# A change to a kernel

A Trainium2 kernel in raw Bass. Each change is traced through the code before it is run; then its result is given, and at the end why.

## The inputs

From the reference program:

~~~python
kernel_name = 'mk_gnn_resnorm_d2_gnn_r8_28f723'
~~~

The reference program's inputs, by name, type and shape:

~~~text
x: float32 [6250, 128]
src: int32 [100000]
dst: int32 [100000]
edge_weight: float32 [100000]
L0_gnn_W1: float32 [128, 128]
L0_gnn_b1: float32 [128]
L0_gnn_W2: float32 [256, 128]
L0_gnn_b2: float32 [128]
L0_gnn_W3: float32 [128, 128]
L0_gnn_b3: float32 [128]
L1_gnn_W: float32 [128, 128]
L1_gnn_b: float32 [128]
~~~

## The kernel

This version passes the check below. Parts that the changes do not touch are left out, as marked.

~~~python
import concourse.bass as bass
from concourse import mybir
from contextlib import ExitStack
P = 128
D = 128
N = 6250
E = 100000
H = -(-N // P)
NP = P * H
HX = -(-H // 4) * 4
GT = 4
GE = GT * P
TA = 2 * GT
PA = 98
T = PA * TA
EP = T * P
G = T // GT
# ... lines 18 to 31 stand in the diff
F32 = mybir.dt.float32
I32 = mybir.dt.int32
U8 = mybir.dt.uint8
U16 = mybir.dt.uint16
def gnn_kernel(nc, x, src, dst, edge_weight, W1, b1, W2, b2, W3, b3, WL, bL, out):
    ds = bass.ds
    IOA = bass.IndirectOffsetOnAxis
    with ExitStack() as ctx:
        def sb(name, shape, dt=F32):
            return ctx.enter_context(nc.sbuf_tensor(name, shape, dt))
        def psum(name, shape):
            return ctx.enter_context(nc.psum_tensor(name, shape, F32))
        def sem(name):
            return ctx.enter_context(nc.semaphore(name))
        def dram(name, shape, dt=F32):
            return nc.dram_tensor(name, shape, dt, kind="Internal").ap()
        q_tab = dram("q_tab", [NP, D])
        c_tab = dram("c_tab", [CROWS + NP, D])
# ... lines 50 to 56 stand in the diff
        ident = sb("ident", [P, P])
# ... lines 58 to 63 stand in the diff
        spare = sb("spare", [P, H])
        trash = sb("trash", [P, 1])
        zeros = sb("zeros", [P, CROWS * D // P // ZP])
        w1 = sb("w1", [P, D])
        w2 = sb("w2", [P, 2, D])
        wpq = sb("wpq", [P, 2, D])
        w3 = sb("w3", [P, D])
        wl = sb("wl", [P, D])
        wlT = sb("wlT", [P, D])
        bias = sb("bias", [P, 3])
        bl_bc = sb("bl_bc", [P, D])
        dst_i = sb("dst_i", [PA, EPA], I32)
        src_i = sb("src_i", [PA, EPA], I32)
        w_a = sb("w_a", [PA, EPA])
        dst_f = sb("dst_f", [PA, EPA])
        src_f = sb("src_f", [PA, EPA])
        prev_i = sb("prev_i", [PA, 1], I32)
        prev_f = sb("prev_f", [PA, 1])
        cont = sb("cont", [PA, EPA])
        cid = sb("cid", [PA, EPA])
        cid_off = sb("cid_off", [PA, 1])
        base_f = sb("base_f", [PA, TA])
        base_i = sb("base_i", [PA, TA], I32)
        rel = sb("rel", [PA, EPA])
        opens = rel
        rel_u8 = sb("rel_u8", [PA, EPA], U8)
# ... lines 90 to 104 stand in the diff
        res = q_sb
# ... lines 106 to 122 stand in the diff
        rstd = sb("rstd", [P, H])
        eps = sb("eps", [P, 1])
        src_idx = sb("src_idx", [P, UN, GT], I32)
        row_bc = sb("row_bc", [P, UN, 2 * GE], U8)
        win = sb("win", [P, UN, GT, D])
        qg = sb("qg", [P, UN, GT, D])
        oh = sb("oh", [P, 2, GE])
        junk = sb("junk", [P, GT, P])
        dup = sb("dup", [P, GT])
        move = sb("move", [P, GT])
        m1 = sb("m1", [P, 2, GE])
        m2 = sb("m2", [P, 2, GE])
        run = sb("run", [P, 2, GE])
# ... lines 136 to 141 stand in the diff
        s_ps = psum("s_ps", [P, 2, GE])
        by_col = lambda a: a[:, :, :].rearrange("p a (b d) -> p (a b) d", d=D)
# ... lines 144 to 163 stand in the diff
        idx_done = sem("idx_done")
        row_ld = [sem(f"row_ld{s}") for s in range(UN)]
        win_ld = [sem(f"win_ld{s}") for s in range(UN)]
        q_ld = [sem(f"q_ld{s}") for s in range(UN)]
        oh_done, m1_done, relu1, z_done, relu2, run_done, t_done, run_ev = map(
            sem, ("oh_done", "m1_done", "relu1", "z_done", "relu2", "run_done", "t_done", "run_ev"))
        run_st = [sem(f"run_st{s}") for s in range(UN)]
        dup_done, move_done = sem("dup_done"), sem("move_done")
        seg_ld = [sem(f"seg_ld{k}") for k in range(CH)]
        x1_sum, var_done, std_done, x1_done = map(sem, ("x1_sum", "var_done", "std_done", "x1_done"))
        res_done, res_st = sem("res_done"), sem("res_st")
        x1T_done, x1T_sb, y_done, y_sb, y_scat = map(sem, ("x1T_done", "x1T_sb", "y_done", "y_sb", "y_scat"))
        row2_ld = [sem(f"row2_ld{s}") for s in range(UN)]
        win2_ld = [sem(f"win2_ld{s}") for s in range(UN)]
        sel_done, mt_done, mt_ev, msg_done, msg_ev = map(sem, ("sel_done", "mt_done", "mt_ev", "msg_done", "msg_ev"))
        acc_add = [sem(f"acc_add{k}") for k in range(NACC)]
        acc_ld = [sem(f"acc_ld{k}") for k in range(len(acc_sb))]
        half_sum, other_half, acc_sum, var2_done, std2_done, out_done = map(
            sem, ("half_sum", "other_half", "acc_sum", "var2_done", "std2_done", "out_done"))
        out_st = [sem(f"out_st{k}") for k in range(len(acc_sb))]
# ... lines 184 to 187 left out
        def i_of(i, r):
            return i + r // UN
        def runs(i, r):
            return not isinstance(i, int) or 0 <= UN * i + r < G
# ... lines 192 to 239 stand in the diff
                    pool.wait_ge(m1_done, grp(i, r - UN) + 1)
                pool.sem_inc(pool_waited, 1)
                for j in range(GT):
                    pool.indirect_dma_start(qg[:, r, j, :], None, q_tab[:, :],
                                            IOA(ap=src_idx[:, r, j:j + 1], axis=0)).then_inc(q_ld[r], 16)
            for r in range(UN):
                gather(0, r)
            with pool.Fori(1, IT) as i:
# ... lines 248 to 251 left out
            for h in range(H):
                pool.indirect_dma_start(rows[:, h, :], None, seg_tab[:, :],
                                        IOA(ap=end_i[:, h:h + 1], axis=0)).then_inc(seg_ld[h // CH], 16)
            for h in range(H):
                if h % CH == 0:
                    pool.wait_ge(y_sb, h // CH + 1)
                pool.indirect_dma_start(c_tab[:, :], IOA(ap=crow_i[:, h:h + 1], axis=0), y[:, h, :], None).then_inc(y_scat, 16)
            pool.wait_ge(acc_zero, 16 * ZP * NACC)
            pool.wait_ge(res_st, 16 * CH)
            def scatter(i, r):
                pool.wait_ge(idx_done, G + 2 + grp(i, r) + 1)
                pool.wait_ge(msg_ev, grp(i, r) + 1)
                for j in range(GT):
# ... lines 265 to 267 left out
                    pool.indirect_dma_start(acc_tab[j][:, :], IOA(ap=src_idx[:, r, j:j + 1], axis=0), msg[:, r, j, :], None,
                                            compute_op=ALU.add).then_inc(acc_add[j], 16)
            for r in range(UN):
                scatter(0, r)
            with pool.Fori(1, IT) as i:
                for r in range(UN):
                    scatter(i, r)
            for c in range(CH):
                k = c % len(acc_sb)
                pool.wait_ge(acc_ld[k], 16 * NACC * (c // len(acc_sb) + 1))
                nc.gpsimd.tensor_tensor(acc_sb[k][:, 0:CH, :], acc_sb[k][:, 0:CH, :], acc_sb[k][:, CH:2 * CH, :], ALU.add).then_inc(half_sum, 1)
        @block.sync
        def _(sp):
            ev = lambda a: a[0:(PA - 1) * EPA].rearrange("(p j) -> p j", j=EPA)
            tail = lambda a: a[(PA - 1) * EPA:E].rearrange("(a j) -> a j", a=1)
            cut = 96
            sp.wait_ge(pads_set, 4)
            for a, sbuf, s in ((dst, dst_i, dst_ld), (src, src_i, src_ld), (edge_weight, w_a, w_ld)):
                sp.dma_start(sbuf[0:cut, :], ev(a)[0:cut, :]).then_inc(s, 16)
                sp.dma_start(sbuf[cut:PA - 1, :], ev(a)[cut:PA - 1, :]).then_inc(s, 16)
# ... lines 288 to 312 stand in the diff
            def windows(i, r, sems):
                sp.sem_inc(sp_waited, 1)
                _, bases = nc.values_load_multi_w_load_instructions(
                    base_row[0:1, ds(GT * grp(i, r), GT)], engines=bass.OrderedEngineSet([mybir.EngineType.SP]), min_val=0, max_val=NP,
                    skip_runtime_bounds_check_because="a count of segments opened before a tile is below the count of nodes")
                for j, base in enumerate(bases):
                    sp.dma_start(win[:, r, j, :], c_tab[ds(base, P), :]).then_inc(sems[r], 16)
            def load0(i, r):
# ... lines 321 to 323 left out
                sp.dma_start(row_bc[:, r, :], seg_row_tab.rearrange("g a e -> g (a e)")[ds(grp(i, r), 1), :].to_broadcast([P, 2 * GE])).then_inc(row_ld[r], 16)
# ... lines 325 to 329 left out
            with sp.Fori(1, IT) as i:
# ... lines 331 to 347 left out
            with sp.Fori(1, IT) as i:
                for r in range(UN):
                    load1(i, r)
            for k in range(NACC):
                sp.wait_ge(acc_add[k], 16 * G)
            for c in range(CH):
                s = c % len(acc_sb)
                if c >= len(acc_sb):
                    sp.wait_ge(out_st[s], 16 * outs(c - len(acc_sb)))
                for k in range(NACC):
                    sp.dma_start(acc_sb[s][:, k * CH:(k + 1) * CH, :], node(acc_tab[k][0:NP, :])[:, c * CH:(c + 1) * CH, :]).then_inc(acc_ld[s], 16)
            for k in range(len(acc_sb)):
                last = max(c for c in range(CH) if c % len(acc_sb) == k)
                sp.wait_ge(out_st[k], 16 * outs(last))
        @block.scalar
        def _(act):
            for sbuf, a in ((w1[:], W1), (w2[:], W2.rearrange("(k p) d -> p k d", p=P)), (w3[:], W3), (wl[:], WL),
                            (bias[:, 0:1], b1.rearrange("(p a) -> p a", a=1)), (bias[:, 1:2], b2.rearrange("(p a) -> p a", a=1)),
# ... lines 366 to 388 stand in the diff
                if old(i, r - 2):
                    act.wait_ge(z_done, grp(i, r - 2) + 1)
                nc.scalar.activation(m1[:, s, :], m1_ps[:, s, :], ACT.Relu, bias=bias[:, 1:2]).then_inc(relu1, 1)
            def relu_2(i, r):
# ... lines 393 to 396 left out
                nc.scalar.activation(m2[:, s, :], z_ps[:, s, :], ACT.Relu, bias=bias[:, 2:3]).then_inc(relu2, 1)
            def store(i, r):
# ... lines 399 to 401 left out
                nc.scalar.activation(run_e[:, r % UN, :, :], t_ps[:, r % 2, :].rearrange("p (t d) -> p t d", d=D), ACT.Copy).then_inc(run_ev, 1)
                act.wait_ge(run_ev, grp(i, r) + 1)
                act.dma_start(seg_tab.rearrange("(g t e) d -> g e t d", e=P, t=GT)[ds(grp(i, r), 1)].rearrange("a e t d -> (a e) t d"),
                              run_e[:, r % UN, :, :]).then_inc(run_st[r % UN], 16)
            def step0(i, r):
                for part, lag in ((relu_1, 0), (relu_2, 1), (store, 3)):
                    if runs(i, r - lag):
                        part(i, r - lag)
# ... lines 410 to 416 left out
            def root(c, var, done):
                act.wait_ge(var, c + 1)
                cols = slice(c * CH, (c + 1) * CH)
                nc.scalar.activation(std[:, cols], mv[:, cols, 1], ACT.Sqrt, bias=eps[:]).then_inc(done, 1)
            for c in range(CH + 2):
# ... lines 422 to 428 left out
                if c >= 2:
                    act.wait_ge(y_done, c - 1)
                    nc.scalar.activation(y[:, (c - 2) * CH:(c - 1) * CH, :], y_ps[c % 2][:, 0:CH, :], ACT.Copy).then_inc(y_sb, 1)
            def mix_ev(i, r):
# ... lines 433 to 436 left out
                nc.scalar.activation(m1[:, s, :], m1_ps[:, s, :], ACT.Copy).then_inc(mt_ev, 1)
            def message_ev(i, r):
# ... lines 439 to 443 left out
                nc.scalar.activation(msg[:, r % UN, :, :], z_ps[:, s, :].rearrange("p (t d) -> p t d", d=D), ACT.Copy).then_inc(msg_ev, 1)
# ... lines 445 to 448 left out
                    message_ev(i, r - 1)
            for r in range(UN):
                step1(0, r)
            with act.Fori(1, IT) as i:
# ... lines 453 to 472 stand in the diff
            def link(ins):
                chain[0] += 1
                ins.then_inc(dve_own, 1)
# ... lines 476 to 502 stand in the diff
            cidv = cid[:, :].rearrange("p (k e) -> p k e", e=P)
            V.tensor_copy(base_i[:], cidv[:, :, 0])
            link(V.tensor_copy(base_f[:], cidv[:, :, 0]))
# ... lines 506 to 548 stand in the diff
                s = r % 2
                dve.wait_ge(row_ld[r % UN], 16 * (i + 1))
                if old(i, r - 2):
                    dve.wait_ge(m1_done, grp(i, r - 2) + 1)
                V.tensor_scalar(oh[:, s, :], row_bc[:, r % UN, 0:GE], iota_p[:], None, ALU.is_equal).then_inc(oh_done, 1)
            def scan(i, r):
# ... lines 555 to 559 left out
                if old(i, r - 1):
                    dve.wait_ge(run_done, grp(i, r))
                    first = run[:, 1 - s, GE - 1:GE]
                V.tensor_tensor_scan(run[:, s, :], row_bc[:, r % UN, GE:2 * GE], m2[:, s, :], first, ALU.mult, ALU.max).then_inc(run_done, 1)
# ... lines 564 to 580 left out
            def moments(c, v, done):
                for h in range(CH):
                    last = V.bn_stats(part[:, h, :], v[:, h, :])
                link(last)
                for h in range(CH):
                    last = V.bn_aggr(mv[:, c * CH + h, :], part[:, h, :])
                last.then_inc(done, 1)
            def normalise(c, v, rooted, done):
                cols = slice(c * CH, (c + 1) * CH)
                dve.wait_ge(rooted, c + 1)
                link(V.reciprocal(rstd[:, cols], std[:, cols]))
                for h in range(CH):
                    n = c * CH + h
                    last = V.tensor_scalar(v[:, h, :], v[:, h, :], mv[:, n, 0:1], rstd[:, n:n + 1], ALU.subtract, ALU.mult)
                last.then_inc(done, 1)
            for c in range(CH + 1):
                if c < CH:
                    dve.wait_ge(seg_ld[c], 16 * CH)
                    for h in range(c * CH, (c + 1) * CH):
                        last = V.scalar_tensor_tensor(x1[:, h, :], rows[:, h, :], full[:, h:h + 1], x_sb[:, h, :], ALU.mult, ALU.add)
# ... lines 601 to 608 left out
            def selections(i, r):
# ... lines 610 to 617 left out
                for j in range(GT):
                    row, col = tile_src(j)
                    last = V.tensor_scalar(sel[:, s, j * P:(j + 1) * P], row, col, w_t[:, ds(GT * grp(i, r) + j, 1)], ALU.is_equal, ALU.mult)
# ... lines 621 to 623 left out
                for j in range(GT):
                    row, col = tile_src(j)
                    last = V.scalar_tensor_tensor(junk[:, j, :], row, col, before[:], ALU.is_equal, ALU.mult, accum_out=dup[:, j:j + 1])
                last.then_inc(dup_done, 1)
            def accumulator_rows(i, r):
# ... lines 629 to 634 left out
                V.tensor_tensor(src_idx[:, r, :], move[:], src_t[:, ds(GT * grp(i, r), GT)], ALU.add).then_inc(idx_done, 1)
# ... lines 636 to 640 left out
            with dve.Fori(1, IT) as i:
                for r in range(UN):
                    step1(i, r)
            for c in range(CH + 1):
                if c < CH:
                    k = c % len(acc_sb)
                    a = acc_sb[k]
                    dve.wait_ge(acc_ld[k], 16 * NACC * (c // len(acc_sb) + 1))
                    V.tensor_tensor(a[:, 2 * CH:3 * CH, :], a[:, 2 * CH:3 * CH, :], a[:, 3 * CH:4 * CH, :], ALU.add).then_inc(other_half, 1)
                    dve.wait_ge(half_sum, c + 1)
                    dve.wait_ge(other_half, c + 1)
                    V.tensor_tensor(a[:, 0:CH, :], a[:, 0:CH, :], a[:, 2 * CH:3 * CH, :], ALU.add).then_inc(acc_sum, 1)
                    dve.wait_ge(acc_sum, c + 1)
                    moments(c, a[:, 0:CH, :], var2_done)
                if c >= 1:
                    normalise(c - 1, acc_sb[(c - 1) % len(acc_sb)][:, 0:CH, :], std2_done, out_done)
# ... lines 657 to 698 stand in the diff
                pe.wait_ge(win_ld[r], 16 * GT * (i + 1))
                pe.wait_ge(oh_done, grp(i, r) + 1)
                if old(i, r - 2):
                    pe.wait_ge(relu1, grp(i, r - 2) + 1)
                for j in range(GT):
                    c = slice(j * P, (j + 1) * P)
                    mm(m1_ps[:, s, c], lhsT=qg[:, r, j, :], rhs=ident[:], start=True, stop=False)
                    last = mm(m1_ps[:, s, c], lhsT=win[:, r, j, :], rhs=oh[:, s, c], start=False, stop=True)
                last.then_inc(m1_done, 1)
            def second(i, r):
# ... lines 709 to 712 left out
                mm(z_ps[:, s, :], lhsT=w3[:], rhs=m1[:, s, :], start=True, stop=True).then_inc(z_done, 1)
            def by_edge(i, r):
# ... lines 715 to 718 left out
                for j in range(GT):
                    c = slice(j * P, (j + 1) * P)
                    last = nc.tensor.transpose(t_ps[:, s, c], run[:, s, c], ident[:])
                last.then_inc(t_done, 1)
            def step0(i, r):
                for part, lag in ((gathered, 0), (second, 1), (by_edge, 3)):
                    if runs(i, r - lag):
                        part(i, r - lag)
            for r in range(UN):
                step0(0, r)
            with pe.Fori(1, IT) as i:
                for r in range(UN):
# ... lines 731 to 736 stand in the diff
                    if c >= 2:
                        pe.wait_ge(x1T_sb, c - 1)
                    for h in range(CH):
                        last = nc.tensor.transpose(x1T_ps[c % 2][:, h, :], x1[:, c * CH + h, :], ident[:])
                    last.then_inc(x1T_done, 1)
                if c >= 1:
# ... lines 743 to 745 left out
                    for h in range(CH):
                        last = mm(y_ps[(c - 1) % 2][:, h, :], lhsT=x1T[(c - 1) % 2][:, h, :], rhs=wlT[:], start=True, stop=True)
                    last.then_inc(y_done, 1)
            def mix(i, r):
# ... lines 750 to 753 left out
                for j in range(GT):
                    c = slice(j * P, (j + 1) * P)
                    last = mm(m1_ps[:, s, c], lhsT=oh[:, s, c], rhs=sel[:, s, c], start=True, stop=True)
                last.then_inc(mt_done, 1)
            def message(i, r):
# ... lines 759 to 763 left out
                for j in range(GT):
                    c = slice(j * P, (j + 1) * P)
                    last = mm(z_ps[:, s, c], lhsT=m1[:, s, c], rhs=win[:, r % UN, j, :], start=True, stop=True)
# ... lines 767 to 794 left out
~~~

## The check

Each version is built for the chip and then run in the instruction-level simulator with its race detector on. The run must end, and the outputs must be finite and agree with the reference within bounds. A version can fail by a data race, a semaphore race, a deadlock, NaN or inf, wrong values, a read of memory that it has not written, or a refusal by the build. The simulator fills memory that was never written with NaN and refuses most reads of bytes that still belong to an earlier tile.

## Change 1, to the kernel above

~~~diff
--- before.py
+++ after.py
@@ -18,14 +18,17 @@
 UN = 4
 IT = G // UN
 EPA = TA * P
-LASTN = N - (P - 1) * H
+LASTN = N - (H - 1) * P
 LASTE = E - (PA - 1) * EPA
 CH = 7
+CN = CH * P
+XL = 16
 CROWS = NP + P
 NACC = GT
 ZP = 5
 EPS = 1e-5
-assert H == CH * CH and G % UN == 0 and 0 < LASTE <= EPA and 0 < LASTN <= H
+WEIGHTS, CONSTS = 8, 13
+assert H == CH * CH and G % UN == 0 and 0 < LASTE <= EPA and 0 < LASTN <= P
 ALU = mybir.AluOpType
 ACT = mybir.ActivationFunctionType
 AX_X = mybir.AxisListType.X
@@ -50,7 +53,6 @@
         seg_tab = dram("seg_tab", [EP, D])
         acc_tab = [dram(f"acc_tab{k}", [CROWS, D]) for k in range(NACC)]
         dst_tab = dram("dst_tab", [T, P])
-        last_tab = dram("last_tab", [1, T])
         base_tab = dram("base_tab", [1, T], I32)
         seg_row_tab = dram("seg_row_tab", [G, 2, GE], U8)
         src_row_tab = dram("src_row_tab", [G, GE], U16)
@@ -58,6 +60,10 @@
         before = sb("before", [P, P])
         after = sb("after", [P, P])
         shift = sb("shift", [P, P])
+        corner = sb("corner", [P, P])
+        ones = sb("ones", [P, P])
+        iota_n = sb("iota_n", [P, CN])
+        chunk_at = sb("chunk_at", [P, CH])
         iota_p = sb("iota_p", [P, 1])
         iota_f = sb("iota_f", [P, P])
         node_id = sb("node_id", [P, H])
@@ -90,15 +96,18 @@
         cont_u8 = sb("cont_u8", [PA, EPA], U8)
         src_u16 = sb("src_u16", [PA, EPA], U16)
         base_row = sb("base_row", [1, T], I32)
-        last_bc = sb("last_bc", [P, T])
+        lasts = sb("lasts", [PA, TA + 1])
+        prev_c = sb("prev_c", [PA, CH])
+        last_c = sb("last_c", [PA, CH])
         src_t = sb("src_t", [P, T])
         src_ti = sb("src_ti", [P, T + 2 * GT], I32)
         rel_t = sb("rel_t", [P, T])
         w_t = sb("w_t", [P, T])
         to_trash = sb("to_trash", [P, T])
         x_sb = sb("x_sb", [P, HX, D])
-        p_sb = sb("p_sb", [P, HX, D])
-        q_sb = sb("q_sb", [P, HX, D])
+        pq_cols = sb("pq_cols", [P, HX, 2, D])
+        p_sb = pq_cols[:, :, 0, :]
+        q_sb = pq_cols[:, :, 1, :]
         rows = q_sb
         x1 = p_sb
         y = x_sb
@@ -106,17 +115,17 @@
         acc_sb = [x_sb, q_sb, p_sb]
         tile_of = sb("tile_of", [P, H])
         tile_i = sb("tile_i", [P, H], I32)
-        start = sb("start", [P, H])
-        end = sb("end", [P, H])
+        tile_less = sb("tile_less", [P, 2, CH, TA])
+        tile_in = sb("tile_in", [P, H])
+        below = sb("below", [P, H])
+        start = sb("start", [P, H + 1])
         full = sb("full", [P, H])
         seg = sb("seg", [P, H])
-        seg_off = sb("seg_off", [P, 1])
+        col_full = sb("col_full", [P, H])
+        col_off = sb("col_off", [P, H])
         crow_i = sb("crow_i", [P, H], I32)
         end_i = sb("end_i", [P, H], I32)
         tmp_h = sb("tmp_h", [P, H])
-        tmp_t = sb("tmp_t", [P, T])
-        xT = sb("xT", [P, GE])
-        hT = sb("hT", [P, GE])
         part = sb("part", [P, CH, 6])
         mv = sb("mv", [P, H, 2])
         std = sb("std", [P, H])
@@ -136,6 +145,11 @@
         run_e = sb("run_e", [P, UN, GT, D])
         sel = m2
         msg = run_e
+        halves = lambda a: a[:, :, :, :].rearrange("p (s a) b d -> p s (a b d)", s=2)
+        above = halves(run_e)
+        node_oh = halves(win)
+        xT = oh
+        hT = qg[:, 0:2, :, :].rearrange("p a t d -> p a (t d)")
         m1_ps = psum("m1_ps", [P, 2, GE])
         z_ps = psum("z_ps", [P, 2, GE])
         t_ps = psum("t_ps", [P, 2, GE])
@@ -144,20 +158,26 @@
         x1T_ps = [by_col(m1_ps), by_col(t_ps)]
         y_ps = [by_col(z_ps), by_col(s_ps)]
         x1T = [by_col(m1), by_col(m2)]
+        edge_rows = [by_col(m1), by_col(m2), by_col(run)]
+        lasts_v = lambda c: s_ps[:, 1, c * CH * (TA + 1):(c + 1) * CH * (TA + 1)].rearrange("p (h k) -> p h k", k=TA + 1)
+        in_col_ps, col_full_ps, end_ps = (s_ps[:, 1, a:a + H] for a in (0, 64, H * (TA + 1)))
+        pq_ps_v = t_ps[:, :, :].rearrange("p a (b k d) -> p a b k d", b=2, d=D)
         pads_set = sem("pads_set")
-        dst_ld, src_ld, w_ld, x_ld, wt_ld = map(sem, ("dst_ld", "src_ld", "w_ld", "x_ld", "wt_ld"))
+        dst_ld, src_ld, w_ld, wt_ld = map(sem, ("dst_ld", "src_ld", "w_ld", "wt_ld"))
+        x_ld = [sem(f"x_ld{k}") for k in range(-(-H // XL))]
         zeros_set, c_zero, acc_zero = map(sem, ("zeros_set", "c_zero", "acc_zero"))
         consts_a, consts = sem("consts_a"), sem("consts")
         dve_own, counted = sem("dve_own"), sem("counted")
         pool_waited, sp_waited = sem("pool_waited"), sem("sp_waited")
         opens_done, cid_sum = sem("opens_done"), sem("cid_sum")
         tabs_ready, dst_st, tabs_st = sem("tabs_ready"), sem("dst_st"), sem("tabs_st")
-        back_ld, base_ld = sem("back_ld"), sem("base_ld")
-        tr_in, tr_out, tr_copied = sem("tr_in"), sem("tr_out"), sem("tr_copied")
-        wpq_done, x_cols = sem("wpq_done"), sem("x_cols")
+        base_ld = sem("base_ld")
+        src_ready, tr_out, tr_copied = sem("src_ready"), sem("tr_out"), sem("tr_copied")
+        wpq_done, wlT_ps, wlT_done = sem("wpq_done"), sem("wlT_ps"), sem("wlT_done")
         xT_ps, xT_sb, hT_ps, hT_sb, pq_ps, pq_sb = map(sem, ("xT_ps", "xT_sb", "hT_ps", "hT_sb", "pq_ps", "pq_sb"))
         q_st = sem("q_st")
-        tile_found, tile_rows = sem("tile_found"), sem("tile_rows")
+        node_oh_done, lasts_ps, tile_found = sem("node_oh_done"), sem("lasts_ps"), sem("tile_found")
+        tile_rows = [sem(f"tile_rows{k}") for k in range(len(edge_rows))]
         start_done, start_next = sem("start_done"), sem("start_next")
         full_done, full_sum = sem("full_done"), sem("full_sum")
         node_rows, p_scat = sem("node_rows"), sem("p_scat")
@@ -192,48 +212,55 @@
         def old(i, r):
             return not isinstance(i, int) or UN * i + r >= 0
         def outs(c):
-            return sum(2 + (d * CH < LASTN) for d in range(c % len(acc_sb), c + 1, len(acc_sb)))
-        node = lambda a: a.rearrange("(p h) d -> p h d", p=P)
+            return sum(1 + (d == CH - 1) for d in range(c % len(acc_sb), c + 1, len(acc_sb)))
+        node = lambda a: a.rearrange("(h p) d -> p h d", p=P)
         block = ctx.enter_context(nc.Block())
         @block.gpsimd
         def _(pool):
-            nc.gpsimd.memset(zeros[:], 0.0).then_inc(zeros_set, 1)
+            nc.gpsimd.memset(ident[:], 0.0).then_inc(consts_a, 1)
+            nc.gpsimd.memset(shift[:], 0.0).then_inc(consts_a, 1)
+            nc.gpsimd.memset(corner[:], 0.0).then_inc(consts_a, 1)
+            nc.gpsimd.memset(ones[:], 1.0).then_inc(consts_a, 1)
             nc.gpsimd.memset(eps[:], EPS).then_inc(consts_a, 1)
-            nc.gpsimd.memset(ident[:], 0.0).then_inc(consts_a, 1)
-            nc.gpsimd.memset(before[:], 1.0).then_inc(consts_a, 1)
-            nc.gpsimd.memset(after[:], 1.0).then_inc(consts_a, 1)
-            nc.gpsimd.memset(shift[:], 0.0).then_inc(consts_a, 1)
             kw = dict(allow_small_or_imprecise_dtypes=True)
+            nc.gpsimd.iota(chunk_at[:], pattern=[[CN, CH]], base=0, channel_multiplier=0, **kw).then_inc(consts, 1)
+            nc.gpsimd.iota(iota_n[:], pattern=[[1, CN]], base=0, channel_multiplier=0, **kw).then_inc(consts, 1)
+            nc.gpsimd.iota(lasts[:, TA:TA + 1], pattern=[[0, 1]], base=0, channel_multiplier=TA, **kw).then_inc(consts, 1)
+            nc.gpsimd.iota(node_id[:], pattern=[[P, H]], base=0, channel_multiplier=1, **kw).then_inc(consts, 1)
+            nc.gpsimd.iota(spare[:], pattern=[[P, H]], base=CROWS, channel_multiplier=1, **kw).then_inc(consts, 1)
             nc.gpsimd.iota(iota_p[:], pattern=[[0, 1]], base=0, channel_multiplier=1, **kw).then_inc(consts, 1)
             nc.gpsimd.iota(iota_f[:], pattern=[[1, P]], base=0, channel_multiplier=0, **kw).then_inc(consts, 1)
-            nc.gpsimd.iota(node_id[:], pattern=[[1, H]], base=0, channel_multiplier=H, **kw).then_inc(consts, 1)
-            nc.gpsimd.iota(spare[:], pattern=[[1, H]], base=CROWS, channel_multiplier=H, **kw).then_inc(consts, 1)
             nc.gpsimd.iota(trash[:], pattern=[[0, 1]], base=NP, channel_multiplier=1, **kw).then_inc(consts, 1)
             pool.wait_ge(consts_a, 5)
             nc.gpsimd.affine_select(out=ident[:], in_=ident[:], compare_op=ALU.not_equal, fill=1.0, base=0,
                                     pattern=[[-1, P]], channel_multiplier=1).then_inc(consts, 1)
-            nc.gpsimd.affine_select(out=before[:], in_=before[:], compare_op=ALU.is_gt, fill=0.0, base=0,
+            nc.gpsimd.affine_select(out=before[:], in_=ones[:], compare_op=ALU.is_gt, fill=0.0, base=0,
                                     pattern=[[-1, P]], channel_multiplier=1).then_inc(consts, 1)
-            nc.gpsimd.affine_select(out=after[:], in_=after[:], compare_op=ALU.is_gt, fill=0.0, base=0,
+            nc.gpsimd.affine_select(out=after[:], in_=ones[:], compare_op=ALU.is_gt, fill=0.0, base=0,
                                     pattern=[[1, P]], channel_multiplier=-1).then_inc(consts, 1)
             nc.gpsimd.affine_select(out=shift[:], in_=shift[:], compare_op=ALU.not_equal, fill=1.0, base=-1,
                                     pattern=[[-1, P]], channel_multiplier=1).then_inc(consts, 1)
-            pool.wait_ge(x_ld, 48)
-            pool.wait_ge(pads_set, 6)
-            nc.gpsimd.tensor_copy(qg[:, 0, :, :], x_sb[:, 0:GT, :]).then_inc(x_cols, 1)
-            with pool.Fori(1, HX // GT) as g:
-                pool.wait_ge(xT_ps, g)
-                nc.gpsimd.tensor_copy(qg[:, 0, :, :], x_sb[:, ds(g * GT, GT), :]).then_inc(x_cols, 1)
-            pool.wait_ge(tile_found, 1)
+            nc.gpsimd.affine_select(out=corner[:], in_=corner[:], compare_op=ALU.not_equal, fill=1.0, base=1 - P,
+                                    pattern=[[1, P]], channel_multiplier=P).then_inc(consts, 1)
+            pool.wait_ge(wt_ld, 16 * WEIGHTS)
+            nc.gpsimd.tensor_tensor(wpq[:, 0, :], w2[:, 0, :], w2[:, 1, :], ALU.subtract).then_inc(wpq_done, 1)
+            nc.gpsimd.tensor_copy(wpq[:, 1, :], w2[:, 1, :]).then_inc(wpq_done, 1)
+            nc.gpsimd.memset(zeros[:], 0.0).then_inc(zeros_set, 1)
             pool.wait_ge(dst_st, 16)
-            pool.wait_ge(q_st, 16)
-            for h in range(H):
-                pool.indirect_dma_start(rows[:, h, :], None, dst_tab[:, :], IOA(ap=tile_i[:, h:h + 1], axis=0)).then_inc(tile_rows, 16)
+            for c in range(CH):
+                k = c % len(edge_rows)
+                pool.wait_ge(tile_found, c + 1)
+                if c >= len(edge_rows):
+                    pool.wait_ge(counted, c - len(edge_rows) + 1)
+                for h in range(CH):
+                    pool.indirect_dma_start(edge_rows[k][:, h, :], None, dst_tab[:, :],
+                                            IOA(ap=tile_i[:, c * CH + h:c * CH + h + 1], axis=0)).then_inc(tile_rows[k], 16)
             pool.wait_ge(node_rows, 1)
             pool.wait_ge(pq_sb, 2 * (HX // GT))
             pool.wait_ge(c_zero, 16 * ZP)
             for h in range(H):
                 pool.indirect_dma_start(c_tab[:, :], IOA(ap=crow_i[:, h:h + 1], axis=0), p_sb[:, h, :], None).then_inc(p_scat, 16)
+            pool.wait_ge(q_st, 16 * (HX // GT))
             def gather(i, r):
                 pool.wait_ge(idx_done, grp(i, r) + 1)
                 if old(i, r - UN):
@@ -288,25 +315,18 @@
                 sp.dma_start(sbuf[PA - 1:PA, 0:LASTE], tail(a)).then_inc(s, 16)
                 if a is dst:
                     sp.dma_start(prev_i[1:PA, :], ev(a)[:, EPA - 1:EPA], allow_slow_non_contiguous=True).then_inc(s, 16)
-            sp.wait_ge(pads_set, 6)
-            xv = x[0:(P - 1) * H, :].rearrange("(p h) d -> p h d", h=H)
-            sp.dma_start(x_sb[0:112, 0:H, :], xv[0:112, :, :]).then_inc(x_ld, 16)
-            sp.dma_start(x_sb[112:P - 1, 0:H, :], xv[112:P - 1, :, :]).then_inc(x_ld, 16)
-            sp.dma_start(x_sb[P - 1:P, 0:LASTN, :], x[(P - 1) * H:N, :].rearrange("(a h) d -> a h d", a=1)).then_inc(x_ld, 16)
             sp.wait_ge(tabs_ready, 1)
             sp.dma_start(dst_tab.rearrange("(p k) e -> p (k e)", p=PA), dst_f[:, :]).then_inc(dst_st, 16)
-            sp.dma_start(last_tab.rearrange("a (p k) -> p (a k)", p=PA),
-                         dst_f[:, :].rearrange("p (k e) -> p k e", e=P)[:, :, P - 1], allow_slow_non_contiguous=True).then_inc(back_ld, 16)
-            sp.wait_ge(back_ld, 16)
-            sp.dma_start(last_bc[:, :], last_tab.to_broadcast([P, T])).then_inc(back_ld, 16)
             sp.wait_ge(tabs_ready, 2)
             sp.dma_start(base_tab.rearrange("a (p k) -> p (a k)", p=PA), base_i[:, :], allow_slow_non_contiguous=True).then_inc(base_ld, 16)
             for a, sbuf in ((seg_row_tab[:, 0, :], rel_u8), (seg_row_tab[:, 1, :], cont_u8), (src_row_tab, src_u16)):
                 sp.dma_start(a.rearrange("(p q) e -> p q e", p=PA), sbuf[:, :].rearrange("p (q e) -> p q e", e=GE)).then_inc(tabs_st, 16)
             sp.wait_ge(base_ld, 16)
             sp.dma_start(base_row[:, :], base_tab[:, :]).then_inc(base_ld, 16)
-            sp.wait_ge(pq_sb, 2 * (HX // GT))
-            sp.dma_start(node(q_tab), q_sb[:, 0:H, :]).then_inc(q_st, 16)
+            for k in range(HX // GT):
+                sp.wait_ge(pq_sb, 2 * k + 2)
+                b = min(H, (k + 1) * GT)
+                sp.dma_start(node(q_tab[k * GT * P:b * P, :]), q_sb[:, k * GT:b, :]).then_inc(q_st, 16)
             sp.wait_ge(tabs_st, 48)
             sp.wait_ge(base_ld, 32)
             sp.wait_ge(p_scat, 16 * H)
@@ -366,23 +386,36 @@
                             (bias[:, 2:3], b3.rearrange("(p a) -> p a", a=1)),
                             (bl_bc[:], bL.rearrange("(a d) -> a d", a=1).to_broadcast([P, D]))):
                 act.dma_start(sbuf, a).then_inc(wt_ld, 16)
+            for k in range(len(x_ld) - 1):
+                act.dma_start(x_sb[:, k * XL:(k + 1) * XL, :], node(x[k * XL * P:(k + 1) * XL * P, :])).then_inc(x_ld[k], 16)
+            act.wait_ge(pads_set, 5)
+            act.dma_start(x_sb[0:LASTN, H - 1, :], x[(H - 1) * P:N, :]).then_inc(x_ld[-1], 16)
+            act.wait_ge(wt_ld, 16 * WEIGHTS)
+            def xT_copy(k):
+                act.wait_ge(xT_ps, k + 1)
+                if k >= 2:
+                    act.wait_ge(hT_ps, k - 1)
+                nc.scalar.activation(xT[:, k % 2, :], m1_ps[:, k % 2, :], ACT.Copy).then_inc(xT_sb, 1)
+            def hT_bias(k):
+                act.wait_ge(hT_ps, k + 1)
+                if k >= 2:
+                    act.wait_ge(pq_ps, 2 * (k - 1))
+                nc.scalar.activation(hT[:, k % 2, :], z_ps[:, k % 2, :], ACT.Identity, bias=bias[:, 0:1]).then_inc(hT_sb, 1)
+            def pq_copy(k):
+                for a in range(2):
+                    act.wait_ge(pq_ps, 2 * k + a + 1)
+                    nc.scalar.activation(pq_cols[:, k * GT + 2 * a:k * GT + 2 * a + 2, :, :], pq_ps_v[:, a], ACT.Copy).then_inc(pq_sb, 1)
+            for k in range(HX // GT + 2):
+                for part, lag in ((xT_copy, 0), (hT_bias, 1), (pq_copy, 2)):
+                    if 0 <= k - lag < HX // GT:
+                        part(k - lag)
             act.wait_ge(zeros_set, 1)
             for tab, s in [(c_tab, c_zero)] + [(a, acc_zero) for a in acc_tab]:
                 v = tab[0:CROWS, :].rearrange("(p a r) d -> a p (r d)", p=P, a=ZP)
                 for a in range(ZP):
                     act.dma_start(v[a], zeros[:, :]).then_inc(s, 16)
-            act.wait_ge(tr_out, 1)
-            nc.scalar.activation(wlT[:], s_ps[:, 1, 0:D], ACT.Copy).then_inc(tr_copied, 1)
-            act.wait_ge(wt_ld, 16 * 8)
-            with act.Fori(0, HX // GT) as g:
-                act.wait_ge(xT_ps, g + 1)
-                nc.scalar.activation(xT[:], m1_ps[:, 0, :], ACT.Copy).then_inc(xT_sb, 1)
-                act.wait_ge(hT_ps, g + 1)
-                nc.scalar.activation(hT[:], z_ps[:, 0, :], ACT.Identity, bias=bias[:, 0:1]).then_inc(hT_sb, 1)
-                act.wait_ge(pq_ps, g + 1)
-                pq = t_ps[:, :, :].rearrange("p a (b f) -> p (a b) f", f=2 * D)
-                nc.scalar.activation(p_sb[:, ds(g * GT, GT), :], pq[:, :, 0:D], ACT.Copy).then_inc(pq_sb, 1)
-                nc.scalar.activation(q_sb[:, ds(g * GT, GT), :], pq[:, :, D:2 * D], ACT.Copy).then_inc(pq_sb, 1)
+            act.wait_ge(wlT_ps, 1)
+            nc.scalar.activation(wlT[:], s_ps[:, 0, 0:D], ACT.Copy).then_inc(wlT_done, 1)
             def relu_1(i, r):
                 s = r % 2
                 act.wait_ge(m1_done, grp(i, r) + 1)
@@ -453,20 +486,17 @@
                 for r in range(UN):
                     step1(i, r)
             step1(IT, 0)
-            xv = out[0:(P - 1) * H, :].rearrange("(p h) d -> p h d", h=H)
             for c in range(CH + 1):
                 if c < CH:
                     root(c, var2_done, std2_done)
                 if c >= 1:
                     act.wait_ge(out_done, c)
-                    a, b = (c - 1) * CH, c * CH
                     s = (c - 1) % len(acc_sb)
-                    act.dma_start(xv[0:112, a:b, :], acc_sb[s][0:112, 0:CH, :]).then_inc(out_st[s], 16)
-                    act.dma_start(xv[112:P - 1, a:b, :], acc_sb[s][112:P - 1, 0:CH, :]).then_inc(out_st[s], 16)
-                    n = min(b, LASTN) - a
-                    if n > 0:
-                        act.dma_start(out[(P - 1) * H + a:(P - 1) * H + a + n, :].rearrange("(a h) d -> a h d", a=1),
-                                      acc_sb[s][P - 1:P, 0:n, :]).then_inc(out_st[s], 16)
+                    w = CH - (c == CH)
+                    a = (c - 1) * CN
+                    act.dma_start(node(out[a:a + w * P, :]), acc_sb[s][:, 0:w, :]).then_inc(out_st[s], 16)
+                    if c == CH:
+                        act.dma_start(out[a + w * P:N, :], acc_sb[s][0:LASTN, w, :]).then_inc(out_st[s], 16)
         @block.vector
         def _(dve):
             chain = [0]
@@ -476,27 +506,49 @@
                 dve.wait_ge(dve_own, chain[0])
             V = nc.vector
             V.memset(prev_i[:], -1).then_inc(pads_set, 1)
-            V.memset(dst_i[:], N).then_inc(pads_set, 1)
-            V.memset(src_i[:], N).then_inc(pads_set, 1)
-            V.memset(w_a[:], 0.0).then_inc(pads_set, 1)
-            V.memset(x_sb[:, H:HX, :], 0.0).then_inc(pads_set, 1)
-            V.memset(x_sb[96:P, LASTN:H, :], 0.0).then_inc(pads_set, 1)
-            link(V.memset(src_ti[:, T:], 0))
+            V.memset(dst_i[96:PA, :], N).then_inc(pads_set, 1)
+            V.memset(src_i[96:PA, :], N).then_inc(pads_set, 1)
+            V.memset(w_a[96:PA, :], 0.0).then_inc(pads_set, 1)
+            V.memset(x_sb[:, H - 1:HX, :], 0.0).then_inc(pads_set, 1)
+            V.memset(src_ti[:, T:], 0)
+            link(V.memset(start[:, H:H + 1], 0.0))
             dve.wait_ge(dst_ld, 64)
             V.tensor_copy(dst_f[:], dst_i[:]).then_inc(tabs_ready, 1)
             dve.wait_ge(tabs_ready, 1)
             link(V.tensor_copy(prev_f[:], prev_i[:]))
+            dve.wait_ge(consts, CONSTS)
+            V.tensor_copy(lasts[:, 0:TA], dst_f[:, :].rearrange("p (k e) -> p k e", e=P)[:, :, P - 1])
+            V.tensor_scalar(prev_c[:], chunk_at[0:PA, :], -1.0, prev_f[:], ALU.mult, ALU.add)
+            link(V.tensor_scalar(last_c[:], chunk_at[0:PA, :], -1.0, dst_f[:, EPA - 1:EPA], ALU.mult, ALU.add))
+            def node_partition(c):
+                s = c % 2
+                if c >= 2:
+                    dve.wait_ge(lasts_ps, c - 1)
+                link(V.tensor_scalar(above[0:PA, s, 0:CN], iota_n[0:PA, :], prev_c[:, c:c + 1], None, ALU.is_gt))
+                V.scalar_tensor_tensor(node_oh[0:PA, s, 0:CN], iota_n[0:PA, :], last_c[:, c:c + 1], above[0:PA, s, 0:CN],
+                                       ALU.is_le, ALU.mult).then_inc(node_oh_done, 1)
+            def node_tile(c):
+                cols = slice(c * CH, (c + 1) * CH)
+                less = tile_less[:, c % 2, :, :]
+                dve.wait_ge(lasts_ps, c + 1)
+                found = lasts_v(c)
+                link(V.tensor_tensor(less, found[:, :, 0:TA], node_id[:, cols].unsqueeze(2).to_broadcast([P, CH, TA]), ALU.is_lt))
+                link(V.tensor_reduce(tile_in[:, cols], less, axis=AX_X, op=ALU.add))
+                link(V.tensor_tensor(tile_of[:, cols], tile_in[:, cols], found[:, :, TA], ALU.add))
+                V.tensor_copy(tile_i[:, cols], tile_of[:, cols]).then_inc(tile_found, 1)
+            for c in range(CH + 1):
+                if c < CH:
+                    node_partition(c)
+                if c >= 1:
+                    node_tile(c - 1)
             V.tensor_tensor(cont[:, 1:], dst_f[:, 1:], dst_f[:, :EPA - 1], ALU.is_equal)
             link(V.tensor_tensor(cont[:, 0:1], dst_f[:, 0:1], prev_f[:], ALU.is_equal))
             V.tensor_copy(cont_u8[:], cont[:])
             link(V.tensor_scalar(opens[:], cont[:], -1.0, 1.0, ALU.mult, ALU.add))
             V.tensor_tensor_scan(cid[:], opens[:], opens[:], 0.0, ALU.add, ALU.max).then_inc(opens_done, 1)
             dve.wait_ge(src_ld, 48)
-            V.tensor_copy(src_f[:], src_i[:]).then_inc(tr_in, 1)
+            V.tensor_copy(src_f[:], src_i[:]).then_inc(src_ready, 1)
             V.tensor_copy(src_u16[:], src_i[:])
-            dve.wait_ge(wt_ld, 16 * 8)
-            V.tensor_tensor(wpq[:, 0, :], w2[:, 0, :], w2[:, 1, :], ALU.subtract)
-            V.tensor_copy(wpq[:, 1, :], w2[:, 1, :]).then_inc(wpq_done, 1)
             dve.wait_ge(cid_sum, 1)
             link(V.tensor_scalar(cid_off[:], s_ps[0:PA, 0, 0:1], -1.0, None, ALU.add))
             link(V.tensor_scalar(cid[:], cid[:], cid_off[:], None, ALU.add))
@@ -506,43 +558,43 @@
             link(V.tensor_tensor(rel[:, :].rearrange("p (k e) -> p k e", e=P), cidv,
                                  base_f[:, :].unsqueeze(2).to_broadcast([PA, TA, P]), ALU.subtract))
             V.tensor_copy(rel_u8[:], rel[:]).then_inc(tabs_ready, 1)
-            V.tensor_copy(tmp_h[:, 0:1], iota_p[:]).then_inc(tr_in, 1)
-            tv = lambda a: a.rearrange("p (q k) -> p k q", k=TA)
-            pv = s_ps[:, :, :].rearrange("p a (b q) -> p (a b) q", q=P)[:, 0:TA, 0:PA]
-            dve.wait_ge(tr_out, 2)
-            V.tensor_copy(tv(src_t[:, :]), pv)
-            link(V.tensor_copy(tv(src_ti[:, 0:T]), pv))
-            V.tensor_scalar(to_trash[:], src_t[:], -1.0, trash[:], ALU.mult, ALU.add)
-            V.tensor_copy(tmp_h[:, 0:1], iota_p[:]).then_inc(tr_copied, 1)
-            dve.wait_ge(tr_out, 3)
-            V.tensor_copy(tv(w_t[:, :]), pv).then_inc(tr_copied, 1)
-            dve.wait_ge(tr_out, 4)
-            V.tensor_copy(tv(rel_t[:, :]), pv).then_inc(tr_copied, 1)
-            dve.wait_ge(back_ld, 32)
-            dve.wait_ge(consts, 9)
-            with dve.Fori(0, H) as h:
-                V.tensor_scalar(tmp_t[:], last_bc[:], node_id[:, ds(h, 1)], None, ALU.is_lt, ALU.add,
-                                accum_out=tile_of[:, ds(h, 1)]).then_inc(counted, 1)
-                dve.wait_ge(counted, h + 1)
-            link(V.tensor_scalar(tile_of[:], tile_of[:], float(T - 1), None, ALU.min))
-            V.tensor_copy(tile_i[:], tile_of[:]).then_inc(tile_found, 1)
-            dve.wait_ge(tile_rows, 16 * H)
-            link(V.tensor_tensor(rows[:, 0:H, :], rows[:, 0:H, :], node_id[:, :].unsqueeze(2).to_broadcast([P, H, P]), ALU.is_lt))
-            link(V.tensor_reduce(start[:], rows[:, 0:H, :], axis=AX_X, op=ALU.add))
-            V.scalar_tensor_tensor(start[:], tile_of[:], float(P), start[:], ALU.mult, ALU.add).then_inc(start_done, 1)
+            for c in range(CH):
+                k = c % len(edge_rows)
+                dve.wait_ge(tile_rows[k], 16 * CH * (c // len(edge_rows) + 1))
+                if c >= 2:
+                    dve.wait_ge(counted, c - 1)
+                for h in range(CH):
+                    n = c * CH + h
+                    last = V.tensor_scalar(above[:, c % 2, h * P:(h + 1) * P], edge_rows[k][:, h, :], node_id[:, n:n + 1], None,
+                                           ALU.is_lt, ALU.add, accum_out=below[:, n:n + 1])
+                last.then_inc(counted, 1)
+            dve.wait_ge(counted, CH)
+            V.scalar_tensor_tensor(start[:, 0:H], tile_of[:], float(P), below[:], ALU.mult, ALU.add).then_inc(start_done, 1)
             dve.wait_ge(start_next, 1)
-            V.tensor_copy(end[:, 0:H - 1], start[:, 1:H])
-            link(V.tensor_copy(end[:, H - 1:H], s_ps[:, 1, 0:1]))
-            link(V.tensor_tensor(full[:], end[:], start[:], ALU.is_gt))
-            V.tensor_tensor_scan(seg[:], full[:], full[:], 0.0, ALU.add, ALU.max).then_inc(full_done, 1)
-            link(V.tensor_scalar(tmp_h[:], end[:], -1.0, 0.0, ALU.add, ALU.max))
+            V.tensor_tensor(full[:], end_ps, start[:, 0:H], ALU.is_gt).then_inc(full_done, 1)
+            link(V.tensor_scalar(tmp_h[:], end_ps, -1.0, 0.0, ALU.add, ALU.max))
             V.tensor_copy(end_i[:], tmp_h[:])
             dve.wait_ge(full_sum, 1)
-            link(V.tensor_scalar(seg_off[:], s_ps[:, 1, 1:2], -1.0, None, ALU.add))
-            link(V.scalar_tensor_tensor(seg[:], seg[:], seg_off[:], spare[:], ALU.add, ALU.subtract))
+            link(V.tensor_copy(col_full[:], col_full_ps))
+            link(V.tensor_tensor_scan(col_off[:], col_full[:], col_full[:], 0.0, ALU.add, ALU.max))
+            link(V.tensor_tensor(col_off[:], col_off[:], col_full[:], ALU.subtract))
+            link(V.tensor_tensor(seg[:], in_col_ps, col_off[:], ALU.add))
+            link(V.tensor_tensor(seg[:], seg[:], spare[:], ALU.subtract))
             link(V.tensor_tensor(seg[:], seg[:], full[:], ALU.mult))
             link(V.tensor_tensor(seg[:], seg[:], spare[:], ALU.add))
             V.tensor_copy(crow_i[:], seg[:]).then_inc(node_rows, 1)
+            def by_tile(n, outs):
+                for a in range(2):
+                    dve.wait_ge(tr_out, 2 * n + a + 1)
+                    for o in outs:
+                        last = V.tensor_copy(o.rearrange("p (q k) -> p k q", k=TA)[:, 4 * a:4 * a + 4, :],
+                                             s_ps[:, 0, :].rearrange("p (b q) -> p b q", q=P)[:, :, 0:PA])
+                    last.then_inc(tr_copied, 1)
+            by_tile(0, [src_t[:, :], src_ti[:, 0:T]])
+            dve.wait_ge(tr_copied, 2)
+            V.tensor_scalar(to_trash[:], src_t[:], -1.0, trash[:], ALU.mult, ALU.add)
+            by_tile(1, [w_t[:, :]])
+            by_tile(2, [rel_t[:, :]])
             def indices(i, r):
                 V.tensor_copy(src_idx[:, r % UN, :], src_ti[:, ds(GT * grp(i, r), GT)]).then_inc(idx_done, 1)
             def one_hot(i, r):
@@ -657,42 +709,62 @@
         @block.tensor
         def _(pe):
             mm = nc.tensor.matmul
-            pe.wait_ge(consts, 9)
-            pe.wait_ge(wt_ld, 16 * 8)
-            nc.tensor.transpose(s_ps[:, 1, 0:D], wl[:], ident[:]).then_inc(tr_out, 1)
-            pe.wait_ge(opens_done, 1)
-            mm(s_ps[0:PA, 0, 0:1], lhsT=after[0:PA, 0:PA], rhs=cid[:, EPA - 1:EPA], start=True, stop=True).then_inc(cid_sum, 1)
-            def by_tile(a, n):
-                for k in range(TA):
-                    last = nc.tensor.transpose(s_ps[:, k // 4, (k % 4) * P:(k % 4) * P + PA], a[:, k * P:(k + 1) * P], ident[0:PA, 0:PA])
-                last.then_inc(tr_out, 1)
-            pe.wait_ge(tr_in, 2)
-            pe.wait_ge(tr_copied, 1)
-            by_tile(src_f, 1)
+            pe.wait_ge(consts, CONSTS)
+            def node_lasts(c):
+                pe.wait_ge(node_oh_done, c + 1)
+                for h in range(CH):
+                    last = mm(lasts_v(c)[:, h, :], lhsT=node_oh[0:PA, c % 2, h * P:(h + 1) * P], rhs=lasts[:], start=True, stop=True)
+                last.then_inc(lasts_ps, 1)
+            def x_transposed(k):
+                if k * GT % XL == 0:
+                    pe.wait_ge(x_ld[k * GT // XL], 16)
+                if k >= 2:
+                    pe.wait_ge(xT_sb, k - 1)
+                for j in range(GT):
+                    last = nc.tensor.transpose(m1_ps[:, k % 2, j * P:(j + 1) * P], x_sb[:, k * GT + j, :], ident[:])
+                last.then_inc(xT_ps, 1)
+            def hidden(k):
+                pe.wait_ge(xT_sb, k + 1)
+                if k >= 2:
+                    pe.wait_ge(hT_sb, k - 1)
+                mm(z_ps[:, k % 2, :], lhsT=w1[:], rhs=xT[:, k % 2, :], start=True, stop=True).then_inc(hT_ps, 1)
+            def p_and_q(k):
+                pe.wait_ge(hT_sb, k + 1)
+                for a in range(2):
+                    if k >= 1:
+                        pe.wait_ge(pq_sb, 2 * k + a - 1)
+                    for j in range(2):
+                        last = mm(pq_ps_v[:, a, j], lhsT=hT[:, k % 2, (2 * a + j) * P:(2 * a + j + 1) * P], rhs=wpq[:, :, :],
+                                  start=True, stop=True)
+                    last.then_inc(pq_ps, 1)
+            pe.wait_ge(wpq_done, 2)
+            for k in range(HX // GT + 2):
+                if k < CH:
+                    node_lasts(k)
+                if k == CH:
+                    pe.wait_ge(opens_done, 1)
+                    mm(s_ps[0:PA, 0, 0:1], lhsT=after[0:PA, 0:PA], rhs=cid[:, EPA - 1:EPA], start=True, stop=True).then_inc(cid_sum, 1)
+                for part, lag in ((x_transposed, 0), (hidden, 1), (p_and_q, 2)):
+                    if 0 <= k - lag < HX // GT:
+                        part(k - lag)
+            pe.wait_ge(start_done, 1)
+            mm(end_ps, lhsT=shift[:], rhs=start[:, 0:H], start=True, stop=False)
+            mm(end_ps, lhsT=corner[:], rhs=start[:, 1:H + 1], start=False, stop=True).then_inc(start_next, 1)
+            pe.wait_ge(full_done, 1)
+            mm(in_col_ps, lhsT=after[:], rhs=full[:], start=True, stop=True)
+            mm(col_full_ps, lhsT=ones[:], rhs=full[:], start=True, stop=True).then_inc(full_sum, 1)
+            pe.wait_ge(src_ready, 1)
+            pe.wait_ge(tabs_ready, 2)
             pe.wait_ge(w_ld, 48)
-            pe.wait_ge(tr_copied, 2)
-            by_tile(w_a, 2)
-            pe.wait_ge(tr_copied, 3)
-            by_tile(rel, 3)
-            pe.wait_ge(wpq_done, 1)
-            pq = t_ps[:, :, :].rearrange("p a (b f) -> p (a b) f", f=2 * D)
-            with pe.Fori(0, HX // GT) as g:
-                pe.wait_ge(x_cols, g + 1)
-                for j in range(GT):
-                    last = nc.tensor.transpose(m1_ps[:, 0, j * P:(j + 1) * P], qg[:, 0, j, :], ident[:])
-                last.then_inc(xT_ps, 1)
-                pe.wait_ge(xT_sb, g + 1)
-                mm(z_ps[:, 0, :], lhsT=w1[:], rhs=xT[:], start=True, stop=True).then_inc(hT_ps, 1)
-                pe.wait_ge(hT_sb, g + 1)
-                for j in range(GT):
-                    last = mm(pq[:, j, :], lhsT=hT[:, j * P:(j + 1) * P], rhs=wpq[:, :, :].rearrange("p a d -> p (a d)"), start=True, stop=True)
-                last.then_inc(pq_ps, 1)
-                pe.wait_ge(pq_sb, 2 * g + 2)
-            pe.wait_ge(start_done, 1)
-            pe.wait_ge(tr_copied, 4)
-            mm(s_ps[:, 1, 0:1], lhsT=shift[:], rhs=start[:, 0:1], start=True, stop=True).then_inc(start_next, 1)
-            pe.wait_ge(full_done, 1)
-            mm(s_ps[:, 1, 1:2], lhsT=after[:], rhs=seg[:, H - 1:H], start=True, stop=True).then_inc(full_sum, 1)
+            for n, a in enumerate((src_f, w_a, rel)):
+                for b in range(2):
+                    if 2 * n + b > 0:
+                        pe.wait_ge(tr_copied, 2 * n + b)
+                    for k in range(4):
+                        last = nc.tensor.transpose(s_ps[:, 0, k * P:k * P + PA], a[:, (4 * b + k) * P:(4 * b + k + 1) * P], ident[0:PA, 0:PA])
+                    last.then_inc(tr_out, 1)
+            pe.wait_ge(tr_copied, 6)
+            nc.tensor.transpose(s_ps[:, 0, 0:D], wl[:], ident[:]).then_inc(wlT_ps, 1)
             def gathered(i, r):
                 s = r % 2
                 pe.wait_ge(q_ld[r], 16 * GT * (i + 1))
@@ -731,6 +803,7 @@
                     step0(i, r)
             for r in range(3):
                 step0(IT, r)
+            pe.wait_ge(wlT_done, 1)
             for c in range(CH + 1):
                 if c < CH:
                     pe.wait_ge(x1_done, c + 1)
~~~

### Trace

1. Hunks, in order.
- Constants: nodes become `(h p)`; H=49, HX=52, CH=7, TA=8, LASTN=6250-6144=106, CN=896, XL=16, CONSTS=13.
- `last_tab` removed; new SBUF `corner`, `ones`, `iota_n`, `chunk_at`, `lasts`, `prev_c`, `last_c`.
- `p_sb` and `q_sb` become two views of one `pq_cols`.
- Aliases: `above`=run_e, `node_oh`=win, `xT`=oh, `hT`=qg, `edge_rows`=m1, m2, run.
- PSUM views `lasts_v`, `in_col_ps`, `col_full_ps`, `end_ps`, all in `s_ps[:, 1]`; `pq_ps_v` in t_ps.
- Semaphores: `x_ld` four, `tile_rows` three, `node_oh_done`, `lasts_ps`, `src_ready`, `wlT_ps`, `wlT_done`.
- Pool: constants, `wpq`, chunked row gathers, later `q_st` wait.
- SP: x loads removed, `q_tab` stored in 13 pieces.
- ACT: x loads, pipelined copies, new output stores.
- DVE: narrower pad memsets, `node_partition`, `node_tile`, counting loop, `by_tile`.
- PE: `node_lasts`, pipelined x stage, segment matmuls, half-size transposes, `wlT_done` wait.

2. Counts. `consts_a`: five memsets, wait 5. `consts`: 8 iotas and 5 affine_selects give 13. `pads_set`: five increments; ACT waits 5, SP waits 4. `x_ld` has 4 entries: k=0..2 load columns 0..47, the last loads column 48 after the memset of `x_sb[:, H - 1:HX, :]`. `x_transposed` waits at k=0,4,8,12 on `x_ld[0..3]`; k=12 reads columns 48..51, all set. `q_st`: 13 DMAs, wait 16*13. `outs`: slot 0 holds chunks 0,3,6, giving 1+1+2=4, equal to the stores issued at c=1,4 and two at c=7. All counts agree.

3. PSUM banks. `s_ps` is [P,2,512] fp32: `s_ps[:, 0]` is one bank, `s_ps[:, 1]` another. `lasts_v(c)` covers columns 63c..63c+62, up to 440; `end_ps` covers 441..489; `in_col_ps` 0..48; `col_full_ps` 64..112. All four lie in the second bank on all 128 partitions. The Trainium skill, page "PSUM — Partial Sum Buffer", states that a TensorE write and a VectorE read in the same bank and quadrant collide even at disjoint columns, and must be kept apart by semaphore.

4. Is the PE write of `lasts_v(c+1)` ordered against the DVE read of `lasts_v(c)`? DVE order: `node_partition(0)`, `node_partition(1)`, `node_tile(0)`, `node_partition(2)`, `node_tile(1)`, and so on.
- `node_partition(0)` raises `node_oh_done` to 1; PE runs `node_lasts(0)`, `lasts_ps`=1.
- `node_partition(1)` has no wait on PE (c<2) and raises `node_oh_done` to 2.
- `node_tile(0)` waits `lasts_ps` >= 1, then reads `found[:, :, 0:TA]` and `found[:, :, TA]` (together columns 0..62).
- PE after `node_lasts(0)` does `x_transposed(0)`, then `node_lasts(1)`, whose only wait is `pe.wait_ge(node_oh_done, c + 1)` = 2. That increment precedes `node_tile(0)`. It writes columns 63..125 of the same bank.
- No PE wait on `tile_found` exists. The waits between, on `x_ld[0]` and `consts`, come from DMA and pool without passing through `node_tile(0)`.
- Middle: `node_lasts(4)` waits 5, from `node_partition(4)`, which precedes `node_tile(3)`. Last: `node_lasts(6)` against `node_tile(5)`. Same gap each time.
The write and the read touch different bytes of one bank and quadrant with nothing ordering them. This is a PSUM bank conflict, present six times.

5. The same bank later. `end_ps` matmuls wait `start_done`, which DVE raises after all `node_tile` calls, whose PSUM reads are linked; closed. Then DVE runs `V.tensor_tensor(full[:], end_ps, ...).then_inc(full_done, 1)` followed by `V.tensor_scalar(tmp_h[:], end_ps, ...)`. PE waits `full_done` only, then writes `in_col_ps` and `col_full_ps`. The second read of `end_ps` comes after the increment, so it is unordered against those writes: a second conflict in this bank. The old code read `end` from SBUF at that point. On values: `shift` with start=True then `corner` with start=False accumulate as intended, and later start=True matmuls clear bits only.

6. Bank `s_ps[:, 0]`. The `cid_sum` matmul writes column 0; DVE reads it after `cid_sum`, linked, before `tabs_ready` reaches 2, which PE awaits before the transposes. Half 0 needs no `tr_copied`; half m waits `tr_copied` >= m; DVE waits `tr_out` >= m+1. The `wl` transpose waits 6, ACT reads after `wlT_ps`. Closed.

7. x pipeline. `x_transposed(k)` waits `xT_sb` k-1 for slot k%2; `xT_copy(k)` waits `hT_ps` k-1; `hidden(k)` waits `hT_sb` k-1; `hT_bias(k)` waits `pq_ps` 2(k-1), covering both halves of `p_and_q(k-2)`. `p_and_q(1)`, a=0 waits `pq_sb` 2, a=1 waits 3? The formula 2k+a-1 gives 1 and 2: the copies a=0 and a=1 of k=0, each of its own bank. At k=12 it gives 23 and 24, the copies of k=11. Each slot is a separate bank. Each `pq_ps_v[:, a, j]` output is 256 columns, inside a bank.

8. Deadlock. `node_partition(c)` waits `lasts_ps` c-1, raised earlier by PE without DVE's later work. `opens_done` follows all `node_tile` calls, which need `lasts_ps`=7 from k=6, before the wait at k=7. Pool gathers for c>=3 wait `counted` c-2; DVE counts chunk c after `tile_rows[k]`, 16*7 per round. Chunk 3 needs `counted` 1, from chunk 0. No cycle.

9. SBUF aliases. `edge_rows[k]` refills wait `counted`; `above` slot reuse waits `counted` c-1. In `node_partition`, the write of `above[s]` at c is separated from the read at c-2 by linked instructions. `qg` gathers follow `pq_sb`=26 on pool, after the last `hT` read. `win` loads follow `p_scat`. `oh` in `one_hot` follows `start_next`, which PE raises after every `hidden`. `rows` gathers follow `q_st`. The waits of `store` for `run_e` are left out.

10. Values at the pad. Nodes up to 6250 fall in partition 97, whose last dst is N. Nodes 6251..6271 match no partition: `found` is 0, `tile_in`=8, `tile_of`=8, rows of tile 8 all below, `start`=1152. The index is in bounds. Node 6250 gets end 1152 below its start, so `full`=0. Nodes 6251..6270 have end equal to start; node 6271 gets end 0 from `start[:, H]`. Node 6249 ends at the start of 6250, E. Correct.

11. Operands. Memsets start at partition 96; no DVE instruction has two PSUM inputs; pool touches no PSUM. Narrowed memsets leave partitions 0..95 to full DMA loads. With interleaved views, `acc_sb[1][:, 0:28]` and `acc_sb[2][:, 0:28]` stay disjoint elements of `pq_cols`. SBUF growth is small: `iota_n` adds 3584 bytes while `xT`, `hT`, `tmp_t`, `last_bc` go.

12. Weighing. Counts, values and waits on bytes close. Two unordered PE-write and DVE-read pairs remain in bank `s_ps[:, 1]`. The first met is `node_lasts(1)` against `node_tile(0)`, unordered on every schedule; the `end_ps` read comes later. The bytes are disjoint, so a pass is possible if the detector needs actual overlap in time or compares bytes only. The forecast is a data race reported as a PSUM bank conflict.

Verdict before the run: it fails with a data race (chance of passing: 25 in 100).

### Result

The version failed with a data race.

~~~text
PsumBankConflict: PSUM bank conflict (core 0): DVE READ(s_ps) and the earlier PE WRITE(s_ps) both use PSUM bank 7, partitions 0-31, and nothing orders them: the earlier instruction is PE instruction #18 and engine DVE is only synchronized with PE instructions through #7.
Prior Instruction I-3429 :  PE Matmult out=[dt.float32@s_ps_set+629:[[1024, 128], [1, 9]]] in=[dt.float32@lasts_set:[[9, 98], [1, 9]], dt.float32@win_set+1792:[[2048, 98], [1, 128]]] start_tensor_calc=True stop_tensor_calc=True tile_size=(128, 128) tile_position=(0, 0)  update:S[lasts_ps]++1
Current Instruction I-2288 : DVE TensorTensor wait:S[lasts_ps]>=1 out=[dt.float32@tile_less_set:[[112, 128], [1, 56]]] in=[dt.float32@s_ps_set+512:[[1024, 128], [9, 7], [1, 8]], dt.float32@node_id_set:[[49, 128], [1, 7], [0, 8]]] op=AluOpType.is_lt  update:S[dve_own]++1
~~~

## Trying a fix

Step 4 found it: PE #18, writing s_ps at 629, is the last matmul of `node_lasts(1)`; the DVE read at 512 is `node_tile(0)`, synchronized only through #7. The repair must supply a `tile_found` wait on PE. In this patch step 5's second `end_ps` read is to precede `full_done`.

~~~diff
--- before.py
+++ after.py
@@ -572,6 +572,6 @@
             V.scalar_tensor_tensor(start[:, 0:H], tile_of[:], float(P), below[:], ALU.mult, ALU.add).then_inc(start_done, 1)
             dve.wait_ge(start_next, 1)
+            link(V.tensor_scalar(tmp_h[:], end_ps, -1.0, 0.0, ALU.add, ALU.max))
             V.tensor_tensor(full[:], end_ps, start[:, 0:H], ALU.is_gt).then_inc(full_done, 1)
-            link(V.tensor_scalar(tmp_h[:], end_ps, -1.0, 0.0, ALU.add, ALU.max))
             V.tensor_copy(end_i[:], tmp_h[:])
             dve.wait_ge(full_sum, 1)
@@ -713,4 +713,6 @@
             def node_lasts(c):
                 pe.wait_ge(node_oh_done, c + 1)
+                if c >= 1:
+                    pe.wait_ge(tile_found, c)
                 for h in range(CH):
                     last = mm(lasts_v(c)[:, h, :], lhsT=node_oh[0:PA, c % 2, h * P:(h + 1) * P], rhs=lasts[:], start=True, stop=True)
~~~

`tile_found` follows both linked reads of `lasts_v`, so each later `node_lasts` starts after them. `node_partition(c + 1)` needs only `lasts_ps` at c, and `node_tile(c)` precedes the wait that needs it, so no cycle appears. With the `end_ps` reads swapped, `full_done` covers both. The main risk is a fault in the SBUF aliases or a left-out line that the first stop hid; the printed waits look closed, so a pass is likelier. Chance of passing: 76 in 100.

The patched version passed the check.

The run confirms that the two edits together pass; the swap of the `end_ps` reads was not tested alone, and the patched version was not run on a chip. The patch cures the fault. It gives up overlap: `node_lasts(c)`, and PE work behind it, waits for `node_tile(c - 1)`. "The repair must supply a `tile_found` wait" is too strong: alternating `lasts_v` between the two banks of `s_ps` would also serve, because `node_lasts(c)` then has to follow only the reads of `node_tile(c - 2)`, and its wait on `node_oh_done` already does.

## Why change 1 failed

The deciding rule is in the message and in the Trainium skill, page "PSUM — Partial Sum Buffer": two engines on one bank and quadrant collide even at disjoint columns, with an error status and wrong reads. A run on a chip is at risk wherever the two overlap in time. Before the change the tile counts read `last_bc` in SBUF, so no such pair existed.

The trace in hindsight. Step 4 decided it. One detail of step 4 is wrong: the wait on `consts` stands before `node_lasts(0)`, not between it and `node_lasts(1)`; the conclusion does not depend on it. Step 8 holds: the patched version keeps every wait of the failing one, adds one on PE, and ran to its end. Step 11 is wrong that SBUF use grows: by the declarations in the diff, and before padding, buffers of 10568 bytes a partition go and 5964 bytes come, so it shrinks. The doubt in step 12 is settled: the detector flags an unordered pair by bank, without byte overlap. The failing run stopped before the second conflict of step 5, and the patched version removes it, so no run shows it. Step 9 marked the `store` waits as left out.

To carry over. When a change packs several PSUM views into one bank and two of TensorE, ScalarE and VectorE use it, check that each access is ordered, by its own wait or through earlier ones, after the other engine's earlier accesses to that bank and quadrant. Disjoint columns do not make the pair safe.
